# A change to a kernel

A Trainium2 kernel in raw Bass. Each change is traced through the code before it is run; then its result is given, and at the end why.

## The inputs

The reference program's inputs, by name, type and shape:

~~~text
x: float32 [32, 128, 256]
ctx_1024: float32 [32, 128, 256]
mask_BxS2_bf1: bool [32, 128]
L0_attn_w_ln1: float32 [256]
L0_attn_w_ln2: float32 [256]
L0_attn_W_qkvz: float32 [256, 3072]
L0_attn_W_ba: float32 [256, 16]
L0_attn_conv_w: float32 [2048, 4]
L0_attn_dt_bias: float32 [8]
L0_attn_A_log: float32 [8]
L0_attn_gate_norm_w: float32 [128]
L0_attn_W_out: float32 [1024, 256]
L0_attn_W_router: float32 [256, 8]
L0_attn_W_gate_e: float32 [8, 256, 128]
L0_attn_W_up_e: float32 [8, 256, 128]
L0_attn_W_down_e: float32 [8, 128, 256]
L0_xattn_Wq: float32 [256, 256]
L0_xattn_bq: float32 [256]
L0_xattn_Wk: float32 [256, 256]
L0_xattn_bk: float32 [256]
L0_xattn_Wv: float32 [256, 256]
L0_xattn_bv: float32 [256]
L0_xattn_Wo: float32 [256, 256]
L0_xattn_bo: float32 [256]
L0_ffn_col_emb: float32 [16, 256]
L0_ffn_gate_w1: float32 [256, 128]
L0_ffn_gate_b1: float32 [128]
L0_ffn_gate_w2: float32 [128, 16]
L0_ffn_gate_b2: float32 [16]
L0_ffn_W_cols: float32 [16, 256, 64]
L0_ffn_b_cols: float32 [16, 64]
L0_ffn_proj_w: float32 [1024, 256]
L0_ffn_proj_b: float32 [256]
L0_ffn_ln_g: float32 [256]
L0_ffn_ln_b: float32 [256]
~~~

## The kernel

This version passes the check below. Parts that the changes do not touch are left out, as marked.

~~~python
from contextlib import ExitStack
import numpy as np
import concourse.bass as bass
import concourse.mybir as mybir
F32 = mybir.dt.float32
BF16 = mybir.dt.bfloat16
U8 = mybir.dt.uint8
U32 = mybir.dt.uint32
ALU = mybir.AluOpType
ACT = mybir.ActivationFunctionType
AX_X = mybir.AxisListType.X
P = 128
D = 256
KC = D // P
HK, HV = 4, 8
DK = 128
QK_BLOCKS = 2 * HK
CONV_BLOCKS = QK_BLOCKS + HV
TAPS = 4
CONV_DIM = CONV_BLOCKS * P
# ... lines 21 to 23 left out
BLK = 32
NBLK = P // BLK
# ... lines 26 to 38 left out
def constants():
# ... lines 40 to 48 left out
    r, q = p % BLK, np.arange(BLK)[None, :]
# ... lines 50 to 62 left out
        self.sem = ctx.enter_context(nc.semaphore(name))
        self.per = per
    def __call__(self, n, c=None):
        c = self.per if c is None else c
        return (self.sem, n * self.per if c == self.per else n * self.per - (self.per - c))
# ... lines 68 to 90 stand in the diff
          wc_d, bc_d, wp_d, bp_d, lng_d, lnb_d, out_d):
    B = x_d.shape[0]
    with ExitStack() as ctx:
        def sb(name, shape, dt=F32):
            return ctx.enter_context(nc.sbuf_tensor(name, shape, dt))
        def sig(name, per=1):
            return Signal(ctx, nc, name, per)
        const = sb("const", [P, CONST_COLS])
        wqkvz = sb("wqkvz", [P, KC, CONV_DIM + HV * P])
# ... lines 100 to 133 left out
        def con(name, rows_=P):
            a, b = CONST[name]
            return const[0:rows_, a:b]
        ident = con("ident")
# ... lines 138 to 143 stand in the diff
        st_a = sb("st_a", [P, 4])
        xn = sb("xn", [P, D])
        xnT = sb("xnT", [P, KC, P])
        ypad = sb("ypad", [P, CONV_BLOCKS, TAPS - 1 + P])
        acc = sb("acc", [P, CONV_BLOCKS, P])
        mixed = sb("mixed", [P, CONV_BLOCKS, P])
        zs = sb("zs", [P, HV, P])
        ba = sb("ba", [P, 2 * HV])
        gate = sb("gate", [P, 10, HV])
        TB, BETA, ADT, NABS, EABS, LNP, SPM, SP, G, MINA = range(10)
        sse = sb("sse", [P, QK_BLOCKS])
        rqk = sb("rqk", [P, QK_BLOCKS])
        krb = sb("krb", [P, HV])
        ckk2 = [sb(f"ckk{i}", [P, HV]) for i in range(2)]
        irk = sb("irk", [P, HV])
        lsub = sb("lsub", [P, SUB, SUB])
        wsub = sb("wsub", [P, SUB, HALF])
        tsub = sb("tsub", [P, SUB, HALF])
        zraw = sb("zraw", [P, HV, BLK])
        zin = sb("zin", [P, HV, BLK])
        u = sb("u", [P, HV, P])
        gseg = sb("gseg", [P, HV, P])
# ... lines 166 to 168 left out
        sqk, ssT = acc[:, 0:QK_BLOCKS, :], acc[:, 0:2, :]
        diag = sb("diag", [P, HV, BLK])
        zblk = sb("zblk", [P, HV, BLK])
        xblk = sb("xblk", [P, HV, BLK])
        ablk = sb("ablk", [P, HV, BLK])
# ... lines 174 to 177 left out
        core = u
# ... lines 179 to 240 left out
        A = [ctx.enter_context(nc.psum_tensor(f"bank_a{i}", [P, 512], F32)) for i in range(4)]
        Bk = [ctx.enter_context(nc.psum_tensor(f"bank_b{i}", [P, 512], F32)) for i in range(4)]
        DOWN = (1, 1, 2, 2, 3, 3, 0, 0)
        GROUPS = ((3, HK), (0, 0), (2, 2 * HK), (1, 3 * HK))
        A_LEVEL = (A[0], A[3])
        TOP, BOT = slice(0, 64), slice(64, P)
        PAIRS = ((slice(0, BLK), slice(BLK, 2 * BLK)), (slice(2 * BLK, 3 * BLK), slice(3 * BLK, P)))
        def quad(bank):
# ... lines 249 to 255 stand in the diff
        ce_ps = sig("ce_ps")
        x_loaded, c_loaded, m_loaded = sig("x_loaded", 16), sig("c_loaded", 16), sig("m_loaded", 16)
        stored = sig("stored", 16)
        passed = sig("passed")
        x_sumsq, x_rstd, x_res, x_norm = sig("x_sumsq"), sig("x_rstd", 2), sig("x_res"), sig("x_norm")
        xnT_ps, xnT_ok = sig("xnT_ps"), sig("xnT_ok")
        qkv_ps, y_ok, tap_last, conv = sig("qkv_ps", 4), sig("y_ok", 4), sig("tap_last", 16), sig("conv", 48)
        mixed_ok = sig("mixed_ok", 4)
        z_ps, ba_ps, zs_ok, ba_ok = sig("z_ps", 2), sig("ba_ps"), sig("zs_ok", 2), sig("ba_ok")
# ... lines 265 to 271 stand in the diff
        lt_ok, l_saved, l_in = sig("lt_ok"), sig("l_saved", 16), sig("l_in", 64)
        sub_step, w_saved, z_in = sig("sub_step", 2 * SUB - 2), sig("w_saved", 64), sig("z_in", 16)
        z_ok, x_ok = sig("z_ok", 4), sig("x_ok", 4)
# ... lines 275 to 314 left out
        def heads(t, half):
            return t[:, 4 * half:4 * half + 4, :]
        def cols(ap, n):
            return ap.unsqueeze(2).to_broadcast([ap.shape[0], ap.shape[1], n])
        block = ctx.enter_context(nc.Block())
        def run(steps, order, engine, before_b):
            plan = [(step.partition("@")[0], int(step.partition("@")[2] or dict(a=0, b=1, c=2)[step[0]])) for step in order]
            assert sorted(steps) == sorted(name for name, _ in plan)
            for trip in range(1, B + 1 + max(lag for _, lag in plan)):
                if trip == 2:
                    before_b()
                for name, lag in plan:
                    n = trip - lag
                    if 1 <= n <= B:
                        steps[name](n)
        @block.sync
        def _(sp):
            def load_x(n):
                if not first(n):
                    sp.wait_ge(*x_norm(n - 1))
                    sp.wait_ge(*x_res(n - 1))
                sp.dma_start(xin[:, :], x_d[n - 1, :, :]).then_inc(x_loaded.sem, 16)
            def b_in(n):
                if not first(n):
                    sp.wait_ge(*cT_ps(n - 1))
                    sp.wait_ge(*madj_ok(n - 1))
                sp.dma_start(cin[:, :], ctx_d[n - 1, :, :]).then_inc(c_loaded.sem, 16)
                sp.dma_start(m_u8[:, :], mask_d[n - 1, :, :].broadcast_to([P, P])).then_inc(m_loaded.sem, 16)
# ... lines 343 to 348 stand in the diff
            def a_l2(n):
                sp.wait_ge(*l_saved(n))
                if not first(n):
                    sp.wait_ge(*sub_step(n - 1))
                for q in range(2):
                    for w in range(2):
                        o = 64 * q + 32 * w
                        sp.dma_start(lsub[o:o + 32, :, :], sub_blocks(l_mem, w)).then_inc(l_in.sem, 16)
            def a_w1(n):
                if first(n):
                    sp.wait_ge(w_b.sem, W_B)
                sp.wait_ge(*sub_step(n))
                for q in range(2):
                    for w in range(2):
                        o = 64 * q + 32 * w
                        sp.dma_start(sub_blocks(z_mem, w)[:, :, HALF * q:HALF * q + HALF],
                                     wsub[o:o + 32, :, :]).then_inc(w_saved.sem, 16)
            def a_w2(n):
                sp.wait_ge(*w_saved(n))
                if not first(n):
                    sp.wait_ge(*z_ok(n - 1, 2))
                sp.dma_start(zraw[:, :, :], z_mem.ap().rearrange("h p i -> p h i")).then_inc(z_in.sem, 16)
            def c_out(n):
                sp.wait_ge(*y_out(n))
                sp.dma_start(out_d[n - 1, :, :], yout[:, :]).then_inc(stored.sem, 16)
            load_x(1)
            for dst, src in loads_a + small_a:
# ... lines 376 to 382 stand in the diff
                sp.dma_start(dst[:], src).then_inc(w_b.sem, 16)
            for dst, src in small_b + dense_wo + raw_qk:
                sp.dma_start(dst, src).then_inc(w_b.sem, 16)
            for dst, src in dense_b:
                sp.dma_start(dst, src, allow_slow_non_contiguous=True).then_inc(w_b.sem, 16)
# ... lines 388 to 393 stand in the diff
        def _(pe):
            mm, tr = nc.tensor.matmul, nc.tensor.transpose
# ... lines 396 to 402 stand in the diff
            def qkv(n, g):
                bank, block = GROUPS[g]
                if first(n):
                    pe.wait_ge(wqkvz_in[block // 4].sem, 16)
                pe.wait_ge(*xnT_ok(n))
                if first(n):
                    if g == 3:
                        pe.wait_ge(*sse_ok(n))
                else:
                    pe.wait_ge(*(zs_ok(n - 1, 2 - g) if g < 2 else core_ok(n - 1, 4 - g)))
                for b in range(4):
                    o = (block + b) * P
                    for c in range(KC):
                        last = mm(A[bank][:, b * P:(b + 1) * P], wqkvz[:, c, o:o + P], xnT[:, c, :],
                                  start=(c == 0), stop=(c == KC - 1))
# ... lines 418 to 424 stand in the diff
                    pe.wait_ge(*(carry_ok, lower_ok)[half](n - 1))
                for c in range(KC):
                    o = CONV_DIM + 512 * half
                    last = mm(A[(0, 3)[half]][:, :], xnT[:, c, :], wqkvz[:, c, o:o + 512],
                              start=(c == 0), stop=(c == KC - 1))
                last.then_inc(z_ps.sem, 1)
            def a_ba(n):
                pe.wait_ge(*xnT_ok(n))
                for c in range(KC):
                    last = mm(A[1][:, D:D + 2 * HV], xnT[:, c, :], wba[:, c, :], start=(c == 0), stop=(c == KC - 1))
                last.then_inc(ba_ps.sem, 1)
            def a_ss(n):
                pe.wait_ge(*ba_ok(n))
                pe.wait_ge(*sq_ok(n))
                for q in range(4):
                    last = mm(A[1][32 * q:32 * q + 32, 0:2 * P], ones[:, :], sqk[:, 2 * q:2 * q + 2, :], start=True, stop=True)
                last.then_inc(ss_ps.sem, 1)
            def a_st(n):
                pe.wait_ge(*ssT_ok(n))
# ... lines 444 to 455 stand in the diff
                pe.wait_ge(*(gseg_ok, gsegb_ok)[half](n))
                mm(quad(A[bank]), ident_bf[:, :], below_bf[:, :].unsqueeze(1).to_broadcast([P, 4, P]), start=True, stop=False)
                mm(A[bank][:, :], con("later"), heads(gseg, half), start=False, stop=True).then_inc(decay_ps.sem, 1)
            def a_kk(n):
                pe.wait_ge(*mixed_ok(n, 1))
                pe.wait_ge(*decay_ok(n, 2))
                for h in range(HK):
                    k = mixed[:, HK + h, :]
                    last = mm(A[3][:, h * P:(h + 1) * P], k, k, start=True, stop=True)
                last.then_inc(kk_ps.sem, 1)
            def a_qk(n):
                pe.wait_ge(*mixed_ok(n, 2))
                pe.wait_ge(*tap_last(n, 12))
                for h in range(HK):
                    last = mm(A[2][:, h * P:(h + 1) * P], mixed[:, HK + h, :], mixed[:, h, :], start=True, stop=True)
                last.then_inc(qk_ps.sem, 1)
            def level_a(n, half):
                if n < B:
# ... lines 474 to 476 left out
                pe.wait_ge(*z_ok(n, 1 + half)).then_inc(passed.sem, 1)
# ... lines 478 to 484 left out
            def level_b(n, half):
                pe.wait_ge(*a_ok(n, 1 + half))
                pe.wait_ge(*x_ok(n, 1 + half)).then_inc(passed.sem, 1)
# ... lines 488 to 493 left out
            def a_pa(n):
                pe.wait_ge(*z_ok(n)).then_inc(passed.sem, 1)
                kkT = kkT2[n % 2]
                for h in range(HV):
                    for up, low in PAIRS:
                        last = mm(A[0][low, BLK * h:BLK * (h + 1)], kkT[up, h, low], zblk[up, h, :], start=True, stop=True)
                last.then_inc(below_ps.sem, 1)
            def a_pb(n):
                pe.wait_ge(*x_ok(n))
                pe.wait_ge(*below_ok(n)).then_inc(passed.sem, 1)
                for h in range(HV):
                    for _, low in PAIRS:
                        last = mm(A[3][low, BLK * h:BLK * (h + 1)], xblk[low, h, :], ablk[low, h, :], start=True, stop=True)
                last.then_inc(join_ps.sem, 1)
            def a_mt(n):
                pe.wait_ge(*score_ok(n))
                pe.wait_ge(*zfull_ok(n)).then_inc(passed.sem, 1)
                kkT = kkT2[n % 2]
                for h in range(HV):
                    part = slice(64 * h, 64 * h + 64)
                    mm(A[0][BOT, part], kkT[TOP, h, BOT], zfull[TOP, h, TOP], start=True, stop=True)
# ... lines 515 to 530 stand in the diff
                    last = mm(A[1 + half][:, b * P:(b + 1) * P], scoreT[:, h, :], u[:, h, :], start=True, stop=True)
                last.then_inc(o_ps.sem, 1)
            def core_T(n, half):
                pe.wait_ge(*core_ok(n, 1 + half))
                if not first(n):
                    pe.wait_ge(*gcw_ok(n - 1))
                for b in range(4):
                    last = tr(Bk[half][:, b * P:(b + 1) * P], core[:, 4 * half + b, :], ident)
                last.then_inc(coreT_ps.sem, 1)
            def project(n, half):
                pe.wait_ge(*coreT_ok(n, 1 + half))
                if first(n):
# ... lines 543 to 547 left out
            def b_cT(n):
                pe.wait_ge(*c_loaded(n))
                for c in range(KC):
                    last = tr(Bk[0][:, c * P:(c + 1) * P], cin[:, c * P:(c + 1) * P], ident)
                last.then_inc(cT_ps.sem, 1)
            def b_v(n):
# ... lines 554 to 559 left out
            def b_x2T(n):
# ... lines 561 to 564 left out
            def b_router(n):
# ... lines 566 to 587 left out
            def b_k(n):
# ... lines 589 to 596 left out
            def b_y1T(n):
# ... lines 598 to 601 left out
            def b_q(n):
# ... lines 603 to 610 left out
            def c_s(n):
# ... lines 612 to 625 left out
            def prob_T(n, b):
# ... lines 627 to 630 left out
            def c_R(n):
# ... lines 632 to 636 left out
            def c_pv(n):
                pe.wait_ge(*pTa_ok(n, 2))
                pe.wait_ge(*pTv_ok(n, 2)).then_inc(passed.sem, 1)
# ... lines 640 to 645 left out
            def c_xo(n):
# ... lines 647 to 650 left out
            def c_y2T(n):
# ... lines 652 to 655 left out
            def c_h(n):
# ... lines 657 to 669 left out
            def c_lg(n):
                pe.wait_ge(*hT_ok(n))
                mm(Bk[1][:, 32:32 + NCOL], hT[:, :], w2[:, :], start=True, stop=True).then_inc(lg_ps.sem, 1)
            def c_wT(n):
                pe.wait_ge(*lchain(n, 5))
                tr(Bk[0][:, 0:P], onehot[:, :], ident).then_inc(wT_ps.sem, 1)
            def c_spread(n):
# ... lines 677 to 691 left out
            for i in range(2 * KC):
                last = mm(Bk[2][:, i * P:(i + 1) * P], ln_wide[:, i, :], ident, start=True, stop=True)
            last.then_inc(ce_ps.sem, 1)
            pe.wait_ge(cen_ok.sem, 2)
            for c in range(KC):
                last = tr(Bk[1][:, c * P:c * P + NCOL], cen[:, c * P:(c + 1) * P], const[0:NCOL, 0:NCOL])
            last.then_inc(ce_ps.sem, 1)
            pe.wait_ge(prep.sem, PREP)
            def before_b():
                pe.wait_ge(w_b.sem, W_B)
# ... lines 702 to 708 stand in the diff
            for name, f in (("a_qkv", qkv), ("b_gu", gate_up), ("c_pT", prob_T)):
                for i in range(4):
                    steps[f"{name}{i}"] = lambda n, f=f, i=i: f(n, i)
            for name, f in (("a_la", level_a), ("a_lb", level_b)):
                for half in range(2):
                    steps[f"{name}{half}"] = lambda n, f=f, half=half: f(n, half)
            run(steps, ORDER["pe"], pe, before_b)
        @block.scalar
        def _(act):
# ... lines 718 to 721 left out
            def a_xT(n):
                act.wait_ge(*xnT_ps(n))
                fn(xnT[:, :, :], A[1][:, 0:D], ACT.Copy).then_inc(xnT_ok.sem, 1)
            def qkv(n, g):
# ... lines 726 to 731 stand in the diff
                        .then_inc(tap_last.sem, 1)
            def zgate(n, half):
                act.wait_ge(*z_ps(n, 1 + half))
                if not first(n):
                    act.wait_ge(*core_ok(n - 1, 1 + half))
                fn(heads(zs, half), quad(A[(0, 3)[half]]), ACT.Silu).then_inc(zs_ok.sem, 1)
            def a_ba(n):
                act.wait_ge(*ba_ps(n))
                fn(ba[:, :], A[1][:, D:D + 2 * HV], ACT.Copy).then_inc(ba_ok.sem, 1)
                act.wait_ge(*ba_ok(n))
                fn(gate[:, TB, :], ba[:, 0:HV], ACT.Tanh, scale=0.5).then_inc(tb_ok.sem, 1)
# ... lines 743 to 748 stand in the diff
                fn(sqk, mixed[:, 0:QK_BLOCKS, :], ACT.Square).then_inc(sq_ok.sem, 1)
            def a_st(n):
                act.wait_ge(*ss_ps(n))
                fn(ssT, A[1][:, 0:2 * P].rearrange("p (e t) -> p e t", t=P), ACT.Copy).then_inc(ssT_ok.sem, 1)
# ... lines 753 to 757 left out
            def exponents(n, half):
                act.wait_ge(*decay_ps(n, 1 + half))
                if half == 0 and not first(n):
                    act.wait_ge(*score_ok(n - 1))
                fn(heads(decay, half), quad(A[(0, 3)[half]]), ACT.Exp).then_inc(decay_ok.sem, 1)
            def a_zf(n):
                act.wait_ge(*z_ok(n))
                for b in range(NBLK):
                    r = slice(BLK * b, BLK * (b + 1))
# ... lines 767 to 773 left out
            def a_mt(n):
                act.wait_ge(*carry_ps(n))
                fn(zfull[BOT, :, TOP], A[0][BOT, :].rearrange("p (h c) -> p h c", c=64), ACT.Copy, scale=-1.0).then_inc(carry_ok.sem, 1)
            def score_z(n, half):
                act.wait_ge(*sz_ps(n, 1 + half))
                fn(scoreT[TOP, 4 * half:4 * half + 4, :], quad(A[1 + half])[TOP, :, :], ACT.Copy).then_inc(sz_ok.sem, 1)
            def read(n, half):
# ... lines 781 to 785 left out
            def core_T(n, half):
                act.wait_ge(*coreT_ps(n, 1 + half))
                fn(heads(coreT, half), quad(Bk[half]), ACT.Copy).then_inc(coreT_ok.sem, 1)
            def b_cT(n):
# ... lines 790 to 794 left out
            def b_x2T(n):
# ... lines 796 to 800 left out
            def expert_silu(n, half):
                act.wait_ge(*gu_ps(n, 1 + 2 * half))
                fn(heads(sg, half), quad(Bk[(1, 3)[half]]), ACT.Silu).then_inc(sg_ok.sem, 1)
# ... lines 804 to 806 left out
            def b_y1T(n):
                act.wait_ge(*y1T_ps(n))
                fn(y1T[:, :, :], Bk[0][:, 0:D], ACT.Copy).then_inc(y1T_ok.sem, 1)
            def b_q(n):
# ... lines 811 to 821 left out
            def prob_T(n, i):
                act.wait_ge(*probT_ps(n, 2 * i + 1))
                fn(probT[:, 2 * i, :, :], quad(Bk[2 * i]), ACT.Copy).then_inc(pTa_ok.sem, 1)
            def c_R(n):
# ... lines 826 to 832 left out
            def c_y2T(n):
                act.wait_ge(*y2T_ps(n))
                fn(y2T[:, :, :], Bk[3][:, 0:D], ACT.Copy).then_inc(y2T_ok.sem, 1)
            def c_h(n):
# ... lines 837 to 850 left out
            def c_wT(n):
# ... lines 852 to 860 left out
            steps = dict(a_sum=a_sum, a_xT=a_xT, a_ba=a_ba, a_sq=a_sq, a_st=a_st, a_ln=a_ln, a_zf=a_zf, a_zo=a_zo, a_mt=a_mt, a_seg=a_seg, c_R=c_R, b_cT=b_cT,
# ... lines 862 to 873 left out
        def _(dve):
            tt, ts, stt = nc.vector.tensor_tensor, nc.vector.tensor_scalar, nc.vector.scalar_tensor_tensor
            def a_xn(n):
# ... lines 877 to 879 left out
            def taps(n, g, k):
                if k == 0:
                    dve.wait_ge(*y_ok(n, g + 1))
                for b in range(4):
                    c = GROUPS[g][1] + b
                    if k == 0:
                        dve.wait_ge(*tap_last(n, 4 * g + b + 1))
                    else:
                        dve.wait_ge(*conv(n, 12 * g + 4 * (k - 1) + b + 1))
                    stt(acc[:, c, :], ypad[:, c, k:k + P], convw[:, c, k:k + 1], acc[:, c, :],
                        ALU.mult, ALU.add).then_inc(conv.sem, 1)
            def a_ss(n):
                dve.wait_ge(*st_ps(n))
                ts(sse[:, :].rearrange("p (q e) -> p q e", e=2),
                   A[1][:, 2 * P:4 * P].rearrange("p (e q r) -> p q e r", q=4, r=32)[:, :, :, 0], EPS_RMS, None, ALU.add).then_inc(sse_ok.sem, 1)
            def values(n, half):
# ... lines 896 to 904 stand in the diff
                          decay[:, :, :].rearrange("p (a b) f -> p a b f", b=2), ALU.mult)
            def a_lower(n):
                dve.wait_ge(*kk_ps(n))
                dve.wait_ge(*decay_ok(n))
                times_decay(kkT2[n % 2], A[3]).then_inc(kkT_ok.sem, 1)
            def a_score(n):
                dve.wait_ge(*qk_ps(n))
                times_decay(scoreT, A[2]).then_inc(score_ok.sem, 1)
            def a_lt(n):
                dve.wait_ge(*kkT_ok(n))
                dve.wait_ge(*kscale(n, 2))
                if not first(n):
                    dve.wait_ge(*l_saved(n - 1))
                kkT = kkT2[n % 2]
                for b in range(NBLK):
                    r = slice(BLK * b, BLK * (b + 1))
                    last = tt(diag[r, :, :], kkT[r, :, r], cols(ckk2[n % 2][r, :], BLK), ALU.mult)
                last.then_inc(lt_ok.sem, 1)
            def a_zin(n):
                dve.wait_ge(*z_in(n))
                for half in range(2):
                    tt(heads(zin, half), heads(zraw, half), cols(ckk2[n % 2][:, 4 * half:4 * half + 4], BLK), ALU.mult).then_inc(z_ok.sem, 1)
                for half in range(2):
                    dve.wait_ge(*z_ok(n, 1 + half))
                    nc.vector.transpose(heads(xblk, half), heads(zin, half)).then_inc(x_ok.sem, 1)
# ... lines 930 to 935 left out
            def level_b(n, half):
                dve.wait_ge(*lb_ps(n, 1 + half))
                tt(heads(zblk, half), heads(zin, half), product(half), ALU.subtract).then_inc(z_ok.sem, 1)
                dve.wait_ge(*z_ok(n, 3 + half))
                nc.vector.transpose(heads(xblk, half), heads(zblk, half)).then_inc(x_ok.sem, 1)
            def a_pa(n):
# ... lines 942 to 944 left out
            def a_low(n):
                dve.wait_ge(*carry_ps(n))
                nc.vector.tensor_copy(scoreT[BOT, :, BOT], A[3][BOT, :].rearrange("p (h c) -> p h c", c=64)).then_inc(lower_ok.sem, 1)
            def core_(n, half):
# ... lines 949 to 953 left out
            def b_hid(n):
                dve.wait_ge(*out_ps(n))
                dve.wait_ge(*x_res(n))
                tt(hmid[:, :], xres[:, :], Bk[3][:, 0:D], ALU.add).then_inc(h_ok.sem, 1)
            def stats(n, k, y):
                done, base = (c_bn, 2 * k - 2) if k else (ln_bn, 0)
                nc.vector.bn_stats(bn[:, k, :], y[:, :]).then_inc(done.sem, 1)
                dve.wait_ge(*done(n, base + 1)).then_inc(passed.sem, 1)
# ... lines 962 to 965 left out
            def b_v(n):
# ... lines 967 to 972 left out
            def b_x2(n):
                dve.wait_ge(*h_rstd(n))
                stt(x2[:, :], hmid[:, :], st_b[:, 2:3], lnrow[:, KC:2 * KC, :].rearrange("p c q -> p (c q)"), ALU.mult, ALU.mult).then_inc(x2_ok.sem, 1)
            def b_top(n):
                dve.wait_ge(*rl_ok(n)).then_inc(passed.sem, 1)
                nc.vector.max(top8[:, :], rl[:, :]).then_inc(top_ok.sem, 1)
                dve.wait_ge(*top_ok(n, 1)).then_inc(passed.sem, 1)
# ... lines 980 to 982 left out
            def routed(n, half):
                dve.wait_ge(*gu_ps(n, 2 + 2 * half))
                dve.wait_ge(*sg_ok(n, 1 + half))
                tt(heads(act_, half), heads(sg, half), quad(Bk[(2, 0)[half]]), ALU.mult).then_inc(act_ok.sem, 1)
            def weighted(n, half):
# ... lines 988 to 999 left out
            def b_k(n):
# ... lines 1001 to 1006 left out
            def b_y1(n):
                normalize(n, 0, y1, y1p).then_inc(yn.sem, 1)
            def smaxes(n, b):
                dve.wait_ge(*s_ps(n, b + 1))
                nc.vector.tensor_reduce(smax[:, 4 * b:4 * b + 4], quad(Bk[b]), AX_X, ALU.max).then_inc(smax_ok.sem, 1)
# ... lines 1012 to 1014 left out
            def prob_T(n, i):
                dve.wait_ge(*probT_ps(n, 2 * i + 2))
                nc.vector.tensor_copy(probT[:, 2 * i + 1, :, :], quad(Bk[2 * i + 1])).then_inc(pTv_ok.sem, 1)
            def c_rec(n):
# ... lines 1019 to 1024 left out
            def c_ao(n):
                dve.wait_ge(*rsum_ok(n))
                dve.wait_ge(*pv_ps(n))
                tt(aoT, rsum, Bk[0][:, 0:D].rearrange("p (a b) -> p a b", b=P), ALU.mult).then_inc(ao_ok.sem, 1)
            def c_sum2(n):
                dve.wait_ge(*xo_ps(n))
                dve.wait_ge(*y1b_ok(n))
                tt(y2p[:, :], y1b[:, :], Bk[2][:, 0:D], ALU.add).then_inc(c_ysum.sem, 1)
# ... lines 1033 to 1036 left out
            def c_lb(n):
                dve.wait_ge(*lg_ps(n))
                tt(lg[:, LBIAS, :], Bk[1][:, 32:32 + NCOL], b2[:, :], ALU.add).then_inc(lb_ok.sem, 1)
            def c_route(n):
# ... lines 1041 to 1044 left out
                dve.wait_ge(*lchain(n, 1)).then_inc(passed.sem, 1)
                nc.vector.max(lmax[:, :], lg[:, LOGIT, :]).then_inc(lchain.sem, 1)
                dve.wait_ge(*lchain(n, 2)).then_inc(passed.sem, 1)
# ... lines 1048 to 1053 left out
            def c_weight(n):
# ... lines 1055 to 1065 left out
            def gated(n, half):
                dve.wait_ge(*wb_ps(n, 1 + half))
                dve.wait_ge(*gc_ok(n, 1 + half))
                tt(heads(gcw, half), heads(gc, half), quad(Bk[half]), ALU.mult).then_inc(gcw_ok.sem, 1)
            def c_sum3(n):
# ... lines 1071 to 1076 left out
            def c_y3(n):
                normalize(n, 2, y3, y3p).then_inc(c_yn.sem, 1)
                dve.wait_ge(*c_yn(n, 2))
                tt(y3g[:, :], y3[:, :], rows[:, LG, :], ALU.mult).then_inc(y3_ok.sem, 1)
                dve.wait_ge(*y3_ok(n, 1))
                tt(y4[:, :], y3g[:, :], y2lb[:, :], ALU.add).then_inc(y3_ok.sem, 1)
# ... lines 1083 to 1092 left out
            nc.vector.tensor_copy(ident_bf[:, :], ident).then_inc(prep.sem, 1)
# ... lines 1094 to 1098 left out
            nc.vector.tensor_copy(lnrow[:, :, :], quad(Bk[2])).then_inc(prep.sem, 1)
# ... lines 1100 to 1107 left out
            def before_b():
                dve.wait_ge(w_b.sem, W_B)
                ts(wout[:, :, :], wout[:, :, :], gnw[:, 0:1], None, ALU.mult).then_inc(cen_ok.sem, 1)
            steps = dict(a_xn=a_xn, a_ss=a_ss, a_lower=a_lower, a_score=a_score, a_lt=a_lt, a_zin=a_zin, a_pa=a_pa, a_low=a_low, b_hid=b_hid, c_rec=c_rec, b_v=b_v,
# ... lines 1112 to 1118 stand in the diff
            for name, f in (("c_max", smaxes),):
                for i in range(4):
                    steps[f"{name}{i}"] = lambda n, f=f, i=i: f(n, i)
            for name, f in (("a_la", level_a), ("a_lb", level_b)):
                for half in range(2):
                    steps[f"{name}{half}"] = lambda n, f=f, half=half: f(n, half)
            for g in range(4):
                for k in range(TAPS - 1):
                    steps[f"a_conv{g}{k}"] = lambda n, g=g, k=k: taps(n, g, k)
            run(steps, ORDER["dve"], dve, before_b)
        @block.gpsimd
        def _(pool):
            tt, ts = nc.gpsimd.tensor_tensor, nc.gpsimd.tensor_scalar
            def power(out, base):
                return tt(out, base, nhalf[:, 0:base.shape[-1]], ALU.pow)
            def a_x(n):
                pool.wait_ge(*x_loaded(n))
                pool.wait_ge(*x_sumsq(n)).then_inc(passed.sem, 1)
# ... lines 1137 to 1139 left out
            def a_xr(n):
                if not first(n):
                    pool.wait_ge(*xh_ok(n - 1)).then_inc(passed.sem, 1)
                ts(xres[:, :], xin[:, :], 1.0, 0.0, ALU.mult, ALU.add).then_inc(x_res.sem, 1)
            def a_ga(n):
                pool.wait_ge(*ba_ok(n))
                tt(gate[:, ADT, :], ba[:, HV:2 * HV], dtb[:, :], ALU.add).then_inc(gates.sem, 1)
                pool.wait_ge(*gates(n, 1)).then_inc(passed.sem, 1)
# ... lines 1148 to 1150 left out
                tt(gate[:, NABS, :], gate[:, MINA, :], gate[:, SPM, :], ALU.subtract).then_inc(gates.sem, 1)
                pool.wait_ge(*tb_ok(n)).then_inc(passed.sem, 1)
                ts(gate[:, BETA, :], gate[:, TB, :], 0.5, 0.5, ALU.mult, ALU.add).then_inc(gates.sem, 1)
            def pairs(ap):
                return ap.rearrange("p (a b) -> p a b", b=HV // HK)
            def a_sc(n):
                pool.wait_ge(*sse_ok(n))
                power(rqk[:, :], sse[:, :]).then_inc(rqk_ok.sem, 1)
                pool.wait_ge(*rqk_ok(n))
                pool.wait_ge(*gates(n, 5))
                rk = cols(rqk[:, HK:2 * HK], HV // HK)
                tt(pairs(krb[:, :]), pairs(gate[:, BETA, :]), rk, ALU.mult).then_inc(kscale.sem, 1)
                pool.wait_ge(*kscale(n, 1))
                if n > 2:
                    pool.wait_ge(*z_ok(n - 2, 2)).then_inc(passed.sem, 1)
                tt(pairs(ckk2[n % 2][:, :]), pairs(krb[:, :]), rk, ALU.mult).then_inc(kscale.sem, 1)
                tt(pairs(irk[:, :]), cols(sse[:, HK:2 * HK], HV // HK), rk, ALU.mult).then_inc(kscale.sem, 1)
            def substitute(n, part):
                if part == 0:
                    pool.wait_ge(*l_in(n))
                    if not first(n):
                        pool.wait_ge(*w_saved(n - 1)).then_inc(passed.sem, 1)
                for j in range(5 * part, 5 * part + 5):
                    w, rest = (wsub if j else sub_eye), SUB - 1 - j
                    if j:
                        pool.wait_ge(*sub_step(n, 2 * j))
                    tt(tsub[:, 0:rest, :], lsub[:, j, j + 1:SUB].unsqueeze(2).to_broadcast([P, rest, HALF]),
                       w[:, j, :].unsqueeze(1).to_broadcast([P, rest, HALF]), ALU.mult).then_inc(sub_step.sem, 1)
                    pool.wait_ge(*sub_step(n, 2 * j + 1))
                    tt(wsub[:, j + 1:SUB, :], w[:, j + 1:SUB, :], tsub[:, 0:rest, :], ALU.subtract).then_inc(sub_step.sem, 1)
            def a_g(n):
                pool.wait_ge(*eln(n))
                tt(gate[:, SP, :], gate[:, SPM, :], gate[:, LNP, :], ALU.add).then_inc(gates.sem, 1)
                pool.wait_ge(*gates(n, 6))
                tt(gate[:, G, :], gate[:, SP, :], negA[:, :], ALU.mult).then_inc(gates.sem, 1)
                pool.wait_ge(*gates(n, 7)).then_inc(passed.sem, 1)
# ... lines 1187 to 1189 left out
            def a_rq(n):
                if not first(n):
                    pool.wait_ge(*o_scale(n - 1))
                ts(ostat[:, RQS, 0:HK], rqk[:, 0:HK], DK ** -0.5, 0.0, ALU.mult, ALU.add).then_inc(o_scale.sem, 1)
                pool.wait_ge(*o_scale(n, 1))
                rq = cols(ostat[:, RQS, 0:HK], HV // HK)
                tt(pairs(ostat[:, RQ2, :]), rq, rq, ALU.mult).then_inc(o_scale.sem, 1)
            def out_scale(n, half):
# ... lines 1198 to 1200 left out
                tt(ostat[:, OM, h], ostat[:, OSS, h], ostat[:, RQ2, h], ALU.mult).then_inc(o_scale.sem, 1)
                pool.wait_ge(*o_scale(n, done + 1)).then_inc(passed.sem, 1)
# ... lines 1203 to 1208 left out
            def b_xh(n):
                pool.wait_ge(*h_ok(n))
                tt(xh[:, :], hmid[:, :], xres[:, :], ALU.add).then_inc(xh_ok.sem, 1)
            def b_mask(n):
                if not first(n):
                    pool.wait_ge(*s_ps(n - 1))
                pool.wait_ge(*m_loaded(n)).then_inc(passed.sem, 1)
# ... lines 1216 to 1218 left out
            def b_rs(n):
                pool.wait_ge(*h_sumsq(n)).then_inc(passed.sem, 1)
# ... lines 1221 to 1223 left out
            def b_rd(n):
                pool.wait_ge(*top_ok(n))
                tt(rmix[:, 0:1], top8[:, 0:1], top8[:, 1:2], ALU.subtract).then_inc(routing.sem, 1)
            def b_rt(n):
                pool.wait_ge(*rtanh(n)).then_inc(passed.sem, 1)
                for i, sign in enumerate((0.5, -0.5)):
                    ts(rmix[:, 2 + i:3 + i], rmix[:, 1:2], sign, 0.5, ALU.mult, ALU.add).then_inc(routing.sem, 1)
                pool.wait_ge(*routing(n, 3)).then_inc(passed.sem, 1)
# ... lines 1232 to 1235 left out
                tt(route[:, :], r12[:, 0, :], r12[:, 1, :], ALU.add).then_inc(routing.sem, 1)
            def rstd(n, k):
                stat, done, base = (c_bn, c_rstd, 2 * k - 2) if k else (ln_bn, ln_rstd, 0)
                pool.wait_ge(*stat(n, base + 2)).then_inc(passed.sem, 1)
# ... lines 1240 to 1242 left out
            def b_y1b(n):
                pool.wait_ge(*yn(n))
                tt(y1b[:, :], y1[:, :], rows[:, BO, :], ALU.add).then_inc(y1b_ok.sem, 1)
            def c_rx(n):
                pool.wait_ge(*c_rstd(n, 2)).then_inc(passed.sem, 1)
                ts(rx[:, 0:1], mv[:, 1, 1:2], lnv[:, 1, 1:2], lnv[:, 1, 1:2], ALU.mult, ALU.mult).then_inc(rx_ok.sem, 1)
                pool.wait_ge(*rx_ok(n, 1)).then_inc(passed.sem, 1)
# ... lines 1250 to 1252 left out
            def c_y2b(n):
                pool.wait_ge(*c_yn(n, 1))
                for out, row in ((y2pb, BP), (y2lb, LB)):
                    tt(out[:, :], y2[:, :], rows[:, row, :], ALU.add).then_inc(y2b_ok.sem, 1)
            def c_sig(n):
                pool.wait_ge(*ltanh(n, 1)).then_inc(passed.sem, 1)
# ... lines 1259 to 1271 left out
            tt(ce_stat[:, 2:3], ce_stat[:, 1:2], nhalf[0:NCOL, 0:1], ALU.pow).then_inc(ce_rnorm.sem, 1)
# ... lines 1273 to 1281 left out
            steps = dict(a_x=a_x, a_ga=a_ga, a_sc=a_sc, a_g=a_g, a_rq=a_rq, a_osc0=lambda n: out_scale(n, 0),
# ... lines 1283 to 1289 left out
def kernel(**inputs):
# ... lines 1291 to 1309 left out
    arrays = dict(
        x=a["x"], ctx=a["ctx_1024"], mask=a["mask_BxS2_bf1"].astype(np.uint8)[:, None, :], const=constants(), spread=spread(),
        wqkvz=rows_first(a["W_qkvz"]), wba=rows_first(a["W_ba"]),
# ... lines 1313 to 1332 left out
~~~

## The check

Each version is built for the chip and then run in the instruction-level simulator with its race detector on. The run must end, and the outputs must be finite and agree with the reference within bounds. A version can fail by a data race, a semaphore race, a deadlock, NaN or inf, wrong values, a read of memory that it has not written, or a refusal by the build. The simulator fills memory that was never written with NaN and refuses most reads of bytes that still belong to an earlier tile.

## Change 1, to the kernel above

~~~diff
--- before.py
+++ after.py
@@ -68,23 +68,22 @@
 def first(n):
     return isinstance(n, int) and n == 1
 ORDER = dict(
-    pe="b_w1@2 b_cT@2 a_qkv3@1 a_qk@1 b_x2T@2 b_v@2 b_router@2 a_vT0@1 b_gu0@2 b_gu1@2 b_gu2@2 a_xT b_gu3@2 "
-       "a_ba b_dn0@2 b_dn1@2 a_qkv0 a_qkv1 b_k@2 a_dec1 a_dec0 b_y1T@2 a_vT1@1 b_q@2 c_s a_kk a_la0@1 a_ss "
-       "a_la1@1 c_pT0 c_pT1 a_st a_lb0@1 a_lb1@1 c_pT2 a_pa@1 c_pT3 a_pb@1 c_R c_pv a_mt@1 c_xo a_sz0@1 "
-       "a_sz1@1 a_o0@1 c_y2T a_o1@1 c_h a_z0 c_lg c_c0 c_c1 c_wT a_z1 c_spread a_qkv2 b_oT0 c_pj0 b_oT1 "
-       "c_pj1 b_w0".split(),
+    pe="b_w1@2 b_cT@2 a_qkv3@1 a_qk@1 b_x2T@2 b_v@2 b_router@2 b_gu0@2 b_gu1@2 b_gu2@2 a_xT b_gu3@2 a_ba b_dn0@2 "
+       "b_dn1@2 a_qkv0 a_qkv1 b_k@2 a_dec1 a_dec0 b_y1T@2 b_q@2 c_s a_kk a_la0@1 a_ss a_la1@1 c_pT0 c_pT1 a_st "
+       "a_lb0@1 a_lb1@1 c_pT2 a_pa@1 c_pT3 a_pb@1 c_R c_pv a_mt@1 c_xo a_sz0@1 a_sz1@1 a_o0@1 c_y2T a_o1@1 c_h "
+       "a_z0 c_lg c_c0 c_c1 c_wT a_z1 c_spread a_qkv2 b_oT0 c_pj0 b_oT1 c_pj1 b_w0".split(),
     act="c_c0@3 c_te@3 c_wT@3 c_c1@3 a_z1@1 b_oT0@2 a_qkv2@1 b_oT1@2 b_sum@2 a_mix2@1 b_cT@2 a_qkv3@1 b_x2T@2 "
        "b_rl@2 a_z0@1 a_sum b_rt@2 b_sg0@2 a_xT a_mix3@1 b_sg1@2 a_ba a_ln a_seg a_qkv0 a_qkv1 a_dec1 "
        "b_y1T@2 a_dec0 a_mix0 a_mix1 b_q@2 a_sq c_exp0 a_st c_exp1 c_exp2 c_exp3 c_pT0 c_pT1 a_zf@1 a_zo@1 "
        "c_R a_mt@1 a_sz0@1 a_sz1@1 c_y2T a_o0@1 c_h a_o1@1 c_lt".split(),
-    dve="c_gc0@3 c_gc1@3 c_weight@3 a_conv20@1 a_conv21@1 a_conv22@1 c_sum3@3 b_hid@2 c_y3@3 b_x2@2 b_v@2 "
-       "b_top@2 a_u0@1 a_conv30@1 a_conv31@1 a_score@1 a_xn a_conv32@1 b_act0@2 b_act1@2 b_ys0@2 b_ys1@2 "
-       "a_conv00 a_conv01 b_y1@2 a_conv02 a_conv10 a_conv11 a_conv12 b_k@2 a_zin@1 c_max0 c_max1 a_lower "
-       "c_max2 a_u1@1 a_la0@1 c_max3 a_la1@1 a_ss a_lb0@1 a_lb1@1 c_pT0 a_pa@1 c_rec c_pT1 a_lt c_ao a_low@1 "
+    dve="c_gc0@3 c_gc1@3 c_weight@3 a_conv20@1 a_conv21@1 a_conv22@1 c_sum3@3 b_hid@2 a_vt0@1 c_y3@3 b_x2@2 b_v@2 "
+       "b_top@2 a_conv30@1 a_conv31@1 a_score@1 a_xn a_conv32@1 b_act0@2 b_act1@2 a_vt1@1 b_ys0@2 b_ys1@2 "
+       "a_conv00 a_conv01 b_y1@2 a_conv02 a_conv10 a_conv11 a_conv12 b_k@2 a_zin@1 c_max0 c_max1 a_lower c_max2 "
+       "a_u0@1 a_la0@1 c_max3 a_la1@1 a_ss a_lb0@1 a_lb1@1 c_pT0 a_u1@1 a_pa@1 c_rec c_pT1 a_lt c_ao a_low@1 "
        "c_sum2 c_y2 c_lb a_core0@1 c_route c_y4@3 a_core1@1".split(),
     pool="a_osc1@2 c_y2b@3 a_sub0@1 a_sub1@1 c_ln2@3 b_rs@2 c_ln3@3 b_xh@2 a_xr@1 a_sub2@1 a_x b_rd@2 b_rt@2 "
        "a_ga a_rq@1 a_g b_ln0@2 a_sc b_y1b@2 b_mask c_ln1 c_rx a_osc0@1 c_sig".split(),
-    sp="a_in@1 c_out@4 a_w1@1 a_w2@1 b_in a_l1 a_l2".split(),
+    sp="a_vo0@1 a_in@1 c_out@4 a_vi0@1 a_vo1@1 a_w1@1 a_w2@1 a_vi1@1 b_in a_l1 a_l2".split(),
 )
 def build(nc, x_d, ctx_d, mask_d, const_d, spread_d, wqkvz_d, wba_d, convw_d, ln12_d, dt_d, alog_d, gnw_d, wout_d,
           wr_d, wg_d, wu_d, wd_d, wq_d, wk_d, wv_d, wo_d, bq_d, bk_d, bv_d, bo_d, ce_d, w1_d, b1_d, w2_d, b2_d,
@@ -138,6 +137,7 @@
         sub_eye = con("sub_eye").rearrange("p (i c) -> p i c", c=HALF)
         l_mem = nc.dram_tensor("lower_rows", [HV, P, BLK], F32)
         z_mem = nc.dram_tensor("inverse_rows", [HV, P, BLK], F32)
+        v_mem = nc.dram_tensor("value_rows", [HV, P, P], F32)
         xin = sb("xin", [P, D])
         xres = sb("xres", [P, D])
         junk_a = sb("junk_a", [P, D])
@@ -249,7 +249,7 @@
             return bank[:, :].rearrange("p (a b) -> p a b", b=P)
         w_a, w_b = sig("weights_a"), sig("weights_b")
         packed = sig("packed", 8)
-        wqkvz_in = [sig(f"wqkvz_in{g}") for g in range(6)]
+        wqkvz_in = [sig(f"wqkvz_in{g}") for g in range(5)]
         prep = sig("prep")
         filled = sig("filled")
         ce_ok, ce_rnorm, cen_ok = sig("ce_ok"), sig("ce_rnorm", 2), sig("cen_ok")
@@ -265,7 +265,8 @@
         tb_ok, eln, gates = sig("tb_ok"), sig("exp_ln", 2), sig("gates", 7)
         ssT_ok, st_ps = sig("ssT_ok"), sig("st_ps")
         sq_ok, ss_ps, sse_ok, rqk_ok, kscale = sig("sq_ok"), sig("ss_ps"), sig("sse_ok"), sig("rqk_ok"), sig("kscale", 3)
-        vT_ps, u_ok = sig("vT_ps", 2), sig("u_ok", 2)
+        vt_ok, u_ok = sig("vt_ok", 2), sig("u_ok", 2)
+        v_moved = [sig(f"v_moved{half}", 80) for half in range(2)]
         gseg_ok, decay_ps, decay_ok = sig("gseg_ok"), sig("decay_ps", 2), sig("decay_ok", 2)
         gsegb_ok, rinv_ok, rexp_ok = sig("gsegb_ok"), sig("rinv_ok"), sig("rexp_ok")
         kk_ps, qk_ps, kkT_ok, score_ok = sig("kk_ps"), sig("qk_ps"), sig("kkT_ok"), sig("score_ok")
@@ -343,6 +344,19 @@
             def a_in(n):
                 if n < B:
                     load_x(n + 1)
+            def v_out(n, half):
+                sp.wait_ge(*vt_ok(n, 1 + half))
+                if not first(n):
+                    sp.wait_ge(*v_moved[half](n - 1))
+                for a in range(NBLK):
+                    r = slice(BLK * a, BLK * (a + 1))
+                    sp.dma_start(v_mem[4 * half:4 * half + 4, :, r].rearrange("h (b r) c -> r h b c", r=BLK),
+                                 acc[r, QK_BLOCKS + 4 * half:QK_BLOCKS + 4 * half + 4, :].rearrange("r h (b c) -> r h b c", c=BLK))\
+                        .then_inc(v_moved[half].sem, 16)
+            def v_in(n, half):
+                sp.wait_ge(*v_moved[half](n, 64))
+                sp.dma_start(heads(mixed[:, QK_BLOCKS:, :], half),
+                             v_mem[4 * half:4 * half + 4, :, :].rearrange("h t v -> t h v")).then_inc(v_moved[half].sem, 16)
             def a_l1(n):
                 sp.wait_ge(*lt_ok(n))
                 sp.dma_start(l_mem.ap().rearrange("h p i -> p h i"), diag[:, :, :]).then_inc(l_saved.sem, 16)
@@ -376,7 +390,7 @@
                 sp.dma_start(dst, src).then_inc(w_a.sem, 16)
             for g in (1, 0, 2, 3, 4, 5):
                 part = slice(512 * g, 512 * g + 512)
-                sp.dma_start(wqkvz[:, :, part], wqkvz_d[:, :, part]).then_inc(wqkvz_in[g].sem, 16)
+                sp.dma_start(wqkvz[:, :, part], wqkvz_d[:, :, part]).then_inc(wqkvz_in[min(g, 4)].sem, 16)
             sp.wait_ge(filled.sem, FILLS)
             sp.dma_start(z_mem.ap().rearrange("h p i -> p h i"), zfull[:, :, 0:BLK]).then_inc(w_b.sem, 16)
             for dst, src in loads_b:
@@ -388,6 +402,9 @@
             def before_b():
                 pass
             steps = dict(a_in=a_in, b_in=b_in, a_l1=a_l1, a_l2=a_l2, a_w1=a_w1, a_w2=a_w2, c_out=c_out)
+            for name, f in (("a_vo", v_out), ("a_vi", v_in)):
+                for half in range(2):
+                    steps[f"{name}{half}"] = lambda n, f=f, half=half: f(n, half)
             run(steps, ORDER["sp"], sp, before_b)
             sp.wait_ge(*stored(B))
         @block.tensor
@@ -396,7 +413,7 @@
             def a_xT(n):
                 pe.wait_ge(*x_norm(n))
                 if not first(n):
-                    pe.wait_ge(*u_ok(n - 1, 1))
+                    pe.wait_ge(*tap_last(n - 1))
                 for c in range(KC):
                     last = tr(A[1][:, c * P:(c + 1) * P], xn[:, c * P:(c + 1) * P], ident)
                 last.then_inc(xnT_ps.sem, 1)
@@ -418,7 +435,7 @@
                 last.then_inc(qkv_ps.sem, 1)
             def zgate(n, half):
                 if first(n):
-                    pe.wait_ge(wqkvz_in[4 + half].sem, 16)
+                    pe.wait_ge(wqkvz_in[4].sem, 32)
                 if first(n):
                     pe.wait_ge(*(decay_ok(n, 1) if half == 0 else kkT_ok(n)))
                 else:
@@ -444,12 +461,6 @@
                 for e in range(2):
                     last = tr(A[1][:, (2 + e) * P:(3 + e) * P], ssT[:, e, :], ident)
                 last.then_inc(st_ps.sem, 1)
-            def values(n, half):
-                pe.wait_ge(*mixed_ok(n, 3 + half))
-                pe.wait_ge(*(tap_last, score_ok)[half](n))
-                for b in range(4):
-                    last = tr(A[1 + half][:, b * P:(b + 1) * P], mixed[:, QK_BLOCKS + 4 * half + b, :], ident)
-                last.then_inc(vT_ps.sem, 1)
             def exponents(n, half):
                 pe.wait_ge(*tap_last(n, (8, 4)[half]))
                 bank = (0, 3)[half]
@@ -515,16 +526,16 @@
                     last = mm(A[3][BOT, part], zfull[BOT, h, BOT], scoreT[BOT, h, BOT], start=True, stop=True)
                 last.then_inc(carry_ps.sem, 1)
             def score_z(n, half):
-                if half == 0 and n < B:
-                    pe.wait_ge(*sse_ok(n + 1))
+                if half == 0:
+                    pe.wait_ge(*(sse_ok(n + 1) if n < B else tap_last(n)))
                 pe.wait_ge(*carry_ok(n))
                 pe.wait_ge(*lower_ok(n))
-                pe.wait_ge(*u_ok(n, 1 + half)).then_inc(passed.sem, 1)
                 for b in range(4):
                     h = 4 * half + b
                     last = mm(A[1 + half][:, b * P:(b + 1) * P], zfull[:, h, :], scoreT[:, h, :], start=True, stop=True)
                 last.then_inc(sz_ps.sem, 1)
             def read(n, half):
+                pe.wait_ge(*u_ok(n, 1 + half)).then_inc(passed.sem, 1)
                 pe.wait_ge(*sz_ok(n, 1 + half)).then_inc(passed.sem, 1)
                 for b in range(4):
                     h = 4 * half + b
@@ -702,7 +713,7 @@
             steps = dict(a_xT=a_xT, a_ba=a_ba, a_ss=a_ss, a_st=a_st, a_kk=a_kk, a_qk=a_qk, a_pa=a_pa, a_pb=a_pb, a_mt=a_mt, b_cT=b_cT, b_v=b_v, b_x2T=b_x2T,
                          b_router=b_router, b_k=b_k, b_y1T=b_y1T, b_q=b_q, c_s=c_s, c_R=c_R, c_pv=c_pv, c_xo=c_xo, c_y2T=c_y2T, c_h=c_h,
                          c_lg=c_lg, c_wT=c_wT, c_spread=c_spread)
-            for name, f in (("a_z", zgate), ("a_vT", values), ("a_dec", exponents), ("a_sz", score_z), ("a_o", read), ("b_oT", core_T), ("b_w", project),
+            for name, f in (("a_z", zgate), ("a_dec", exponents), ("a_sz", score_z), ("a_o", read), ("b_oT", core_T), ("b_w", project),
                             ("b_dn", down), ("c_c", columns), ("c_pj", mix)):
                 for half in range(2):
                     steps[f"{name}{half}"] = lambda n, f=f, half=half: f(n, half)
@@ -726,6 +737,8 @@
                 bank, block = GROUPS[g]
                 act.wait_ge(*qkv_ps(n, g + 1))
                 fn(ypad[:, block:block + 4, TAPS - 1:], quad(A[bank]), ACT.Copy).then_inc(y_ok.sem, 1)
+                if g >= 2 and not first(n):
+                    act.wait_ge(*v_moved[g - 2](n - 1, 64))
                 for b in range(4):
                     c = block + b
                     fn(acc[:, c, :], A[bank][:, b * P:(b + 1) * P], ACT.Copy, scale=convw[:, c, TAPS - 1:TAPS])\
@@ -743,6 +756,8 @@
             def silu(n, g):
                 block = GROUPS[g][1]
                 act.wait_ge(*conv(n, 12 * g + 12))
+                if g >= 2 and not first(n):
+                    act.wait_ge(*u_ok(n - 1, g - 1))
                 fn(mixed[:, block:block + 4, :], acc[:, block:block + 4, :], ACT.Silu).then_inc(mixed_ok.sem, 1)
             def a_sq(n):
                 act.wait_ge(*mixed_ok(n, 2))
@@ -896,9 +911,12 @@
                 if not first(n):
                     dve.wait_ge(*coreT_ps(n - 1))
                 dve.wait_ge(*kscale(n, 3))
-                dve.wait_ge(*vT_ps(n, 1 + half))
-                tt(heads(u, half), quad(A[1 + half]), cols(irk[:, 4 * half:4 * half + 4], P), ALU.mult)\
+                dve.wait_ge(*v_moved[half](n))
+                tt(heads(u, half), heads(mixed[:, QK_BLOCKS:, :], half), cols(irk[:, 4 * half:4 * half + 4], P), ALU.mult)\
                     .then_inc(u_ok.sem, 1)
+            def value_T(n, half):
+                dve.wait_ge(*mixed_ok(n, 3 + half))
+                nc.vector.transpose(heads(acc[:, QK_BLOCKS:, :], half), heads(mixed[:, QK_BLOCKS:, :], half)).then_inc(vt_ok.sem, 1)
             def times_decay(out, bank):
                 return tt(out[:, :, :].rearrange("p (a b) f -> p a b f", b=2),
                           quad(bank).unsqueeze(2).to_broadcast([P, 4, 2, P]),
@@ -1112,7 +1130,7 @@
                          b_x2=b_x2, b_top=b_top, b_k=b_k, b_y1=b_y1, c_ao=c_ao, c_sum2=c_sum2,
                          c_y2=c_y2, c_lb=c_lb, c_route=c_route, c_weight=c_weight, c_sum3=c_sum3, c_y3=c_y3,
                          c_y4=c_y4)
-            for name, f in (("a_u", values), ("a_core", core_), ("b_act", routed), ("b_ys", weighted), ("c_pT", prob_T),
+            for name, f in (("a_u", values), ("a_vt", value_T), ("a_core", core_), ("b_act", routed), ("b_ys", weighted), ("c_pT", prob_T),
                             ("c_gc", gated)):
                 for half in range(2):
                     steps[f"{name}{half}"] = lambda n, f=f, half=half: f(n, half)
~~~

### Trace

1. The diff in order.
- ORDER: pe loses a_vT0/a_vT1. dve gains a_vt0/a_vt1, and a_u0/a_u1 move later. sp gains a_vo0/1 and a_vi0/1.
- New DRAM tensor v_mem [8,128,128].
- wqkvz_in shrinks from 6 to 5 semaphores. vT_ps gives way to vt_ok (per 2), and two v_moved (per 80) are added.
- sp gets v_out (4 DMAs from acc to v_mem) and v_in (v_mem to mixed). The load loop uses `min(g, 4)`.
- pe: a_xT waits tap_last(n-1); zgate waits 32; the transposes into A[1]/A[2] go; the u_ok wait moves from score_z to read; score_z waits tap_last(B) on the last trip.
- act: qkv waits v_moved and silu waits u_ok for g >= 2.
- dve: values reads mixed instead of PSUM, and value_T writes acc.

2. Is the layout right? The vector transpose works on 32x32 blocks, so acc[32a+r, h, 32b+c] = mixed[32a+c, h, 32b+r], with partitions as channels and the free dim as time. v_out writes v_mem[h, 32b+r, 32a+c] from acc[32a+r, h, 32b+c], which is time 32b+r, channel 32a+c. v_in reads "h t v -> t h v". The result is [t, h, v], the same arrangement the PE transpose gave, with partition t matching irk. Both operands are fp32 in SBUF, legal for VectorE.

3. v_moved counts. v_out adds 4*16 = 64, v_in waits 80n-16 and adds 16, and v_out(n) waits 80(n-1). For n=1 the thresholds are 64 and 80, for n=2 they are 144 and 160. Each threshold needs every increment issued so far, so no partial completion can meet it. v_mem's read-after-write is held by the 64 wait and its reuse by the 80 wait.

4. wqkvz_in[4] gets 16+16. Only zgate waits on it, for 32, the whole total. qkv uses block//4 = 1, 0, 2, 3. Sound.

5. acc value blocks. g=2 has block 8 (half 0), g=3 has block 12 (half 1). Could act overwrite acc while v_out reads it? `act.wait_ge(*v_moved[g - 2](n - 1, 64))` precedes the tap writes. value_T waits mixed_ok(n, 3+half), so silu has finished reading acc. sqk and ssT lie in blocks 0..7.

6. mixed value blocks. v_in follows vt_ok through v_out, so the transpose has read them. silu(n) waits u_ok(n-1, g-1), which is 1 for g=2 and 2 for g=3, so values(n-1) has read them.

7. PSUM after the removals. A[1]: a_xT(n) waits tap_last(n-1), so act has drained qkv3(n-1). sz0(n) waits sse_ok(n+1), or tap_last(B) at the end. A[2]: the last use before sz1 is qk, read by a_score, and a_mt waits score_ok(n) earlier on pe. o0/o1 still wait sz_ok, and u_ok moved to read, the first reader of u. No bank is left open.

8. Does the new order hang? In trip T, a_vt0 needs mix2(T-1), which follows qkv2, b_oT1 and b_sum on act; b_hid and conv22 precede a_vt0 on dve. The new act waits name values produced in trip T-1. sp a_vo0 delays a_in, but act's a_mix2 comes before a_sum. a_vt1 needs a_mix3, behind act a_xT; that needs a_xn, which is earlier on dve. a_vi1 follows a_w1/a_w2, which need sub_step from pool, and a_u1 comes after a_zin. No cycle shows in the printed lines.

9. Semaphore total: one more than before (+2 -1). The whole count cannot be formed from the printed lines. The DMA's four-dim patterns have 32-element contiguous runs; the Trainium skill does not give a dim limit for these DMAs.

10. The moved reads in values: what else does it read? `cols(irk[:, 4 * half:4 * half + 4], P)`. irk is one buffer, `sb("irk", [P, HV])`, unlike ckk2, which has two. Its writer is pool a_sc(n): `tt(pairs(irk[:, :]), ...)`. a_sc has lag 0 and a_u0/a_u1 have lag 1, so in trip T a_sc writes irk(T) while a_u reads irk(T-1). What keeps the write behind the read?

11. Waits in a_sc(T): sse_ok(T), rqk_ok(T), gates(T,5), kscale(T,1), z_ok(T-2,2). No u_ok among them. gates come from pool work on ba_ok and tb_ok. z_ok(T-2,2) belongs to a_zin in trip T-1. Of these waits only sse_ok(T), from a_ss(T), is raised by dve itself in this trip.

12. Old dve order: "c_max2 a_u1@1 a_la0@1 c_max3 a_la1@1 a_ss". Both a_u0(T-1) and a_u1(T-1) came before a_ss(T) in VectorE's strict FIFO, and sse_ok(T) covered the irk reads.

13. New dve order: "a_u0@1 a_la0@1 c_max3 a_la1@1 a_ss a_lb0@1 a_lb1@1 c_pT0 a_u1@1". a_u0 is still covered. a_u1(T-1) now stands after a_ss(T).

14. Trip 2: dve a_ss(2) raises sse_ok to 2. Pool runs power, krb, ckk and then writes irk(2). Meanwhile dve waits in a_lb0(1), a_lb1(1) and c_pT0(1), which need pe and act, before a_u1(1) reads irk[:, 4:8]. Its waits are coreT_ps(n-1) (skipped for n=1), kscale(1,3) = 3 and v_moved[1](1) = 80. kscale is only a lower bound and stays met after a_sc(2), so it does not keep pool out.

15. Could something else hold pool? Before a_sc stand a_ga, a_rq@1, a_g and b_ln0@2. Their printed waits are ba_ok, tb_ok, o_scale(n-1), eln and ln_bn, and pool's own gates and o_scale(n, 1). The first two and eln come from act's work before a_sq; ln_bn comes from dve statistics tied to y1, ahead of this region. rqk is read by pool itself. None depends on a_u1(T-1), and the full a_sc body is printed. Middle trips repeat the pattern; in trip B+1 a_sc does not run, so the last item is spared.

16. Weighing. The irk read by a_u1(n) and the write by a_sc(n+1) are unordered for every n < B, and pool will likely write first, giving heads 4..7 the next item's scale. That would also be wrong values, but the race detector meets the unordered pair first. The layout, v_moved counts and banks hold. The forecast is a data race on irk.

Verdict before the run: it fails with a data race (chance of passing: 4 in 100).

### Result

The version failed with a data race.

~~~text
RaceCondition: Single-core race (core 0)
WRITE(irk) without proper synchronization with prior op READ(irk) which is DVE instruction #109, but this WRITE is only synchronized with DVE instructions through #104.
Prior Instruction I-20621 : DVE TensorTensor wait:S[v_moved1]>=80 out=[dt.float32@u_set+512:[[1024, 128], [1, 512]]] in=[dt.float32@mixed_set+1536:[[2048, 128], [1, 512]], dt.float32@irk_set+4:[[8, 128], [1, 4], [0, 128]]] op=AluOpType.mult  update:S[u_ok]++1
Current Instruction I-30421 :  PL TensorTensor out=[dt.float32@irk_set:[[8, 128], [1, 8]]] in=[dt.float32@sse_set+4:[[8, 128], [1, 4], [0, 2]], dt.float32@rqk_set+4:[[8, 128], [1, 4], [0, 2]]] op=AluOpType.mult  update:S[kscale]++1
~~~

## Trying a fix

Steps 10 to 16 found this fault. The READ of `irk_set+4`, DVE #109 behind `v_moved1>=80`, is `a_u1`; the Pool WRITE of `irk_set`, which raises `kscale`, is `a_sc` for the next item, synchronized only through DVE #104. A repair must put `a_u1@1` ahead of `a_ss`, whose `sse_ok` Pool awaits.

~~~diff
--- before.py
+++ after.py
@@ -80,5 +80,5 @@
        "b_top@2 a_conv30@1 a_conv31@1 a_score@1 a_xn a_conv32@1 b_act0@2 b_act1@2 a_vt1@1 b_ys0@2 b_ys1@2 "
        "a_conv00 a_conv01 b_y1@2 a_conv02 a_conv10 a_conv11 a_conv12 b_k@2 a_zin@1 c_max0 c_max1 a_lower c_max2 "
-       "a_u0@1 a_la0@1 c_max3 a_la1@1 a_ss a_lb0@1 a_lb1@1 c_pT0 a_u1@1 a_pa@1 c_rec c_pT1 a_lt c_ao a_low@1 "
+       "a_u0@1 a_la0@1 c_max3 a_la1@1 a_u1@1 a_ss a_lb0@1 a_lb1@1 c_pT0 a_pa@1 c_rec c_pT1 a_lt c_ao a_low@1 "
        "c_sum2 c_y2 c_lb a_core0@1 c_route c_y4@3 a_core1@1".split(),
     pool="a_osc1@2 c_y2b@3 a_sub0@1 a_sub1@1 c_ln2@3 b_rs@2 c_ln3@3 b_xh@2 a_xr@1 a_sub2@1 a_x b_rd@2 b_rt@2 "
~~~

Both reads of irk now precede `a_ss` of the next item on VectorE, so `sse_ok` orders them before the Pool write. No count or allocation changes. The new risk is a hang, but `a_u1` needs only `v_moved[1]`, fed through `a_vt1`, `a_vo1` and `a_vi1`, plus the previous `coreT_ps` and `kscale`; none waits for this trip's `a_ss`. The SP queue reaches `a_vi1` after `a_w2`, which `a_zin` already needed. A hidden second race in the new DMA traffic remains the main doubt. Chance of passing: 86 in 100.

The patched version passed the check.

The run confirms that both `irk` reads, placed ahead of `a_ss`, close the race; the patched version was not run on a chip. The patch cures the fault. It gives up the later place of `a_u1`, so `a_ss` now also stands behind the `v_moved[1]` wait; the rest of the change stays. The cause's "must put" is too strong: the write has to be kept off bytes still unread, and queue order is one way.

## Why change 1 failed

The deciding rule: an overwrite by another engine must be ordered after the last read of the old bytes, here through an increment that comes after that read. `kscale(n, 3)` only holds the reader behind its own write. Before the change both `a_u` steps stood ahead of `a_ss` on the dve queue, so the wait on `sse_ok(n)` covered the reads of the single `irk`.

A chip could be harmed too (not run): the engines run in parallel and synchronise only through semaphores, so heads 4 to 7 could take the next item's scale.

The trace in hindsight. The forecast was right, and by the real cause. Steps 12 and 13 decided it.

Step 14 is false where it says dve waits in "a_lb0(1), a_lb1(1) and c_pT0(1)". `c_pT0` has no suffix, so its lag is 2 and trip 2 gives n = 0: it does not run. Only the two `a_lb` steps intervene, with two dve instructions each, which fits the gap between the two DVE numbers in the message.

Step 15 placed the `ln_bn` statistics by lines partly left out; in trip 2 `b_ln0@2` does not run either. The message settles that nothing else ordered the write behind the read. The pass of the patched version settles the hang of step 8 and the semaphore total of step 9 for that version, in the build and simulator only.

To carry over. When a step is moved later on one engine's queue, list every buffer it reads or writes and check whether another engine's later conflicting access was held only by a semaphore raised by a step it has now slipped behind.
